# A change to a kernel

A Trainium2 kernel in raw Bass. Each change is traced through the code before it is run; then its result is given, and at the end why.

## The inputs

From the reference program:

~~~python
kernel_name = 'mk_xattn_ffn_d1_seqx_r8_e18c1c'
~~~

The reference program's inputs, by name, type and shape:

~~~text
x: float32 [8, 128, 256]
ctx_2048: float32 [8, 128, 256]
pos_BxS2: int32 [8, 128]
itok_BxS_4096_4607: int32 [8, 128]
L0_xattn_Wq: float32 [2048, 256]
L0_xattn_Wk: float32 [512, 256]
L0_xattn_Wv: float32 [512, 256]
L0_xattn_Wo: float32 [256, 2048]
L0_xattn_q_norm_w: float32 [128]
L0_xattn_k_norm_w: float32 [128]
L0_ffn_router_w: float32 [8, 256]
L0_ffn_down_w: float32 [8, 16, 256]
L0_ffn_up_w: float32 [8, 256, 16]
~~~

## The kernel

This version passes the check below. Parts that the changes do not touch are left out, as marked.

~~~python
import math
from contextlib import ExitStack
import concourse.bass as bass
from concourse import mybir
F32 = mybir.dt.float32
F32R = mybir.dt.float32r
I32 = mybir.dt.int32
ALU = mybir.AluOpType
ACT = mybir.ActivationFunctionType
AX = mybir.AxisListType
B, S, D = 8, 128, 256
HEADS, KV, HD = 16, 4, 128
REP = HEADS // KV
P = 128
DT = D // P
HALF = HD // 2
NE, NI = 8, 16
EI = NE * NI
GRP = REP * HD
KEYS = 2 * S
CH = DT * GRP
GROUPS = B * KV
RMS_EPS, LN_EPS = 1e-6, 1e-5
PAIR = 2 * KV
LOOP_FROM = PAIR + 1
LOOP_TO = GROUPS - PAIR + 1
TAIL_TO = GROUPS + KV + 1
MAGIC = 1.5 * 2.0 ** 23
TWO_PI = (6.28125, 0.0019350051879882812, 3.019916050561733e-07)
PI_F32 = 3.1415925
def after(engine, sem, count):
    if not (isinstance(count, int) and count <= 0):
        engine.wait_ge(sem, count)
def xattn_ffn(nc, x_d, ctxT_d, pos_d, w_d, norm_d, ffn_in_d, up_d, freq_d, out_d):
    x_rows = x_d.rearrange("b s d -> (b s) d")
    ctx_rows = ctxT_d.rearrange("b p n -> (b p) n")
    out_rows = out_d.rearrange("b s d -> (b s) d")
    with ExitStack() as ctx:
        def sb(name, shape, dt=F32):
            return ctx.enter_context(nc.sbuf_tensor(name, shape, dt))
        def sem(name):
            return ctx.enter_context(nc.semaphore(name))
# ... lines 43 to 45 left out
        ln_eps = sb("ln_eps", [P, 1])
        rms_eps = sb("rms_eps", [P, REP])
        half_pi = sb("half_pi", [P, 1])
        wK, wV, wQ, wO = 0, 1, 2, 6
        w_order = [wK, wQ, wV, wQ + 1, wQ + 2, wO, wQ + 3, wO + 1, wO + 2, wO + 3]
        RAW = 5
        w_raw = sb("w_raw", [P, RAW, CH])
# ... lines 53 to 58 left out
        freq = sb("freq", [P, HALF])
        pos_i = sb("pos_i", [P, 2 * B], I32)
        pos_f = sb("pos_f", [P, 2 * B])
        cos_t = sb("cos_t", [P, 2 * B * HALF])
        sin_t = sb("sin_t", [P, 2 * B * HALF])
        q_tab = [sb(f"q_tab{i}", [P, 2, 2, HALF]) for i in range(2)]
        k_tab = [sb(f"k_tab{i}", [P, 2, 2, 2, HALF]) for i in range(2)]
        x_ln = sb("x_ln", [P, D])
        x_res = sb("x_res", [P, D])
        x2 = sb("x2", [P, D])
        x_out = sb("x_out", [P, D])
        bn6 = sb("bn6", [P, 2, 6])
        mv = sb("mv", [P, 2, 2])
        ve = sb("ve", [P, 2])
        rstd = sb("rstd", [P, 2])
        xn = sb("xn", [P, D])
        xn2 = sb("xn2", [P, D])
        xT_hi = [sb(f"xT_hi{i}", [P, DT, P], F32R) for i in range(2)]
        xT_lo = [sb(f"xT_lo{i}", [P, DT, P], F32R) for i in range(2)]
        ctx_raw = sb("ctx_raw", [P, DT, P])
        cT_hi = sb("cT_hi", [P, DT, P], F32R)
        cT_lo = sb("cT_lo", [P, DT, P], F32R)
        kcos = sb("kcos", [P, KV, HD])
        ksin = sb("ksin", [P, KV, HD])
        krot = sb("krot", [P, KV, HD])
        krot_n = sb("krot_n", [P, KV, HD])
        kss = sb("kss", [P, KV])
# ... lines 86 to 88 left out
        kT_lo = [sb(f"kT_lo{i}", [P, KV, KEYS], F32R) for i in range(2)]
        v_hi = [sb(f"v_hi{i}", [P, 2, KV * HD], F32R) for i in range(2)]
        v_lo = [sb(f"v_lo{i}", [P, 2, KV * HD], F32R) for i in range(2)]
        qprod = sb("qprod", [P, 2, REP, HD])
        qcos, qsin = qprod[:, 0], qprod[:, 1]
        qrot = sb("qrot", [P, REP, HD])
# ... lines 95 to 97 left out
        qT_hi = sb("qT_hi", [P, REP, P], F32R)
        qT_lo = sb("qT_lo", [P, REP, P], F32R)
        smax = sb("smax", [P, REP])
        sbias = sb("sbias", [P, REP])
        probs = sb("probs", [P, REP, KEYS])
        turns = qprod[:, :, :, :].rearrange("p k h d -> p (k h d)")
        ang = probs[:, :, :].rearrange("p h n -> p (h n)")
        psums = sb("psums", [P, REP])
        rsums = sb("rsums", [P, REP])
# ... lines 107 to 110 left out
        x2T = sb("x2T", [P, DT, P])
# ... lines 112 to 124 left out
        def bank(name):
            return ctx.enter_context(nc.psum_tensor(name, [P, 512], F32))
        ps_q = bank("ps_q")
        ps_kv = bank("ps_kv")
        ps_tr = bank("ps_tr")
        ps_s = [bank("ps_s0"), bank("ps_s1")]
        ps_pT = [bank("ps_pT0"), bank("ps_pT1")]
        ps_att = ps_pT[1]
        ps_o = bank("ps_o")
        s_pos, s_small, s_xln, s_ctx, s_xres, s_store = (
            sem(n) for n in ("pos_loaded", "small_loaded", "xln_loaded", "ctx_loaded", "xres_loaded", "out_stored"))
        s_w = [sem(f"w_loaded{i}") for i in range(10)]
        s_norm = sem("norm_weights_loaded")
        s_const = sem("constants_made")
        s_whi, s_wlo_dve, s_wlo_pool = sem("w_hi_made"), sem("w_lo_dve"), sem("w_lo_pool")
        s_posf, s_ang, s_abs, s_trig = sem("pos_float"), sem("angles_made"), sem("abs_made"), sem("trig_made")
        s_dve = sem("dve_chain")
        s_pool = sem("pool_chain")
        s_qtab, s_ktab = sem("q_tables_made"), sem("k_tables_made")
# ... lines 144 to 147 left out
        s_xTps, s_xThi, s_xTlo = sem("xT_in_psum"), sem("xT_hi_made"), sem("xT_lo_made")
        s_chi, s_clo = sem("ctx_hi_made"), sem("ctx_lo_made")
        s_kvps, s_kprod, s_ksq = sem("kv_in_psum"), sem("k_products"), sem("k_squares")
        s_kadd, s_kve, s_krs, s_kn = sem("k_rotated"), sem("k_var_eps"), sem("k_rstd"), sem("k_normed")
        s_kTps, s_kThi, s_kTlo = sem("kT_in_psum"), sem("kT_hi_made"), sem("kT_lo_made")
        s_vhi, s_vlo = sem("v_hi_made"), sem("v_lo_made")
        s_qps, s_qprod, s_qsq = sem("q_in_psum"), sem("q_products"), sem("q_squares")
        s_qrot, s_qve, s_qscale = sem("q_rotated"), sem("q_var_eps"), sem("q_scale_made")
        s_qTps, s_qThi, s_qTlo = sem("qT_in_psum"), sem("qT_hi_made"), sem("qT_lo_made")
# ... lines 157 to 169 left out
        s_f = sem("ffn_chain")
        s_agTps, s_agT = sem("agT_in_psum"), sem("agT_made")
        s_y, s_out = sem("y_in_psum"), sem("out_made")
        w_late = [(wQ + 2, wO), (wQ + 3, wO + 1), (wO + 2,), (wO + 3,)]
        w_dve = {0: (wQ + 2, 5), 1: (wQ + 3, 7)}
        w_pool = {0: (wO, 6), 1: (wO + 1, 8), 2: (wO + 2, 9), 3: (wO + 3, 10)}
        def raw(c):
            return w_raw[:, w_order.index(c) % RAW, :]
        def pair_cols(j):
            return slice(j * 2 * P, (j + 1) * 2 * P)
        def flags(n):
            s, b = n % KV, n // KV
            return s, b, b % 2
        def run_slots(engine, slot):
            for n in range(LOOP_FROM):
                slot(n, n)
# ... lines 186 to 191 left out
        block = ctx.enter_context(nc.Block())
        @block.sync
        def _(sp):
            def load_ctx(r, first=False):
                sp.dma_start(ctx_raw[:, :, :], ctx_rows[r, :].rearrange("p (t n) -> p t n", t=DT)).then_inc(s_ctx, 16)
            def load_w(c):
                sp.dma_start(raw(c), w_d[c]).then_inc(s_w[c], 16)
            sp.dma_start(pos_i[:, :], pos_d).then_inc(s_pos, 16)
            sp.dma_start(freq[:, :], freq_d.partition_broadcast(P)).then_inc(s_pos, 16)
            sp.dma_start(x_ln[:, :], x_rows[0:P, :]).then_inc(s_xln, 16)
            load_ctx(slice(0, P))
            for c in w_order[:3]:
                load_w(c)
            sp.dma_start(norm_w[:, :, :, :].rearrange("p a h f -> p (a h f)"),
                         norm_d.partition_broadcast(P)).then_inc(s_norm, 16)
            for c in w_order[3:RAW]:
                load_w(c)
            sp.dma_start(ffn_in_w[:, :, :], ffn_in_d).then_inc(s_small, 16)
            sp.dma_start(up_w[:, :], up_d).then_inc(s_small, 16)
            sp.wait_ge(s_xn, KV)
            sp.dma_start(x_ln[:, :], x_rows[P:2 * P, :]).then_inc(s_xln, 16)
            sp.wait_ge(s_chi, KV)
            sp.wait_ge(s_clo, KV)
            load_ctx(slice(P, 2 * P))
            split_by = (s_wlo_pool, s_wlo_dve, s_wlo_pool, s_wlo_dve, s_wlo_dve)
            for c, split, count in zip(w_order[RAW:], split_by, (1, 1, 2, 2, 3)):
                sp.wait_ge(split, count)
                load_w(c)
            def step(g, b):
                row = g * (P // KV)
                def rows(ahead):
                    at = row + ahead * P
                    return slice(at, at + P) if isinstance(at, int) else bass.ds(at, P)
                if b + 2 < B:
                    sp.wait_ge(s_xn, g + 2 * KV)
                    sp.dma_start(x_ln[:, :], x_rows[rows(2), :]).then_inc(s_xln, 16)
                if b < B:
                    after(sp, s_x2, g)
                    sp.dma_start(x_res[:, :], x_rows[rows(0), :]).then_inc(s_xres, 16)
                if b + 2 < B:
                    sp.wait_ge(s_chi, g + 2 * KV)
                    sp.wait_ge(s_clo, g + 2 * KV)
                    load_ctx(rows(2))
                if b >= 2:
                    sp.wait_ge(s_out, g - KV)
                    sp.dma_start(out_rows[rows(-2), :], x_out[:, :]).then_inc(s_store, 16)
            for b in range(2):
                step(KV * b, b)
            with sp.Fori(0, B - 4) as turn:
                step(sp.snap(turn * KV + 2 * KV), 2)
            for b in range(B - 2, B + 2):
                step(KV * b, b)
            sp.wait_ge(s_store, 16 * B)
        @block.gpsimd
        def _(pool):
            g_ = nc.gpsimd
            count = [0]
            def link(ins):
                count[0] += 1
                ins.then_inc(s_pool, 1)
                pool.wait_ge(s_pool, count[0])
            g_.memset(neg_half[:, :], -0.5).then_inc(s_const, 1)
            g_.memset(ln_eps[:, :], LN_EPS)
            g_.memset(rms_eps[:, :], HD * RMS_EPS)
            g_.memset(half_pi[:, :], math.pi / 2).then_inc(s_const, 1)
            link(g_.memset(ident[:, :], 0.0))
            g_.affine_select(out=ident[:, :], in_=ident[:, :], compare_op=ALU.not_equal, fill=1.0, base=0,
                             pattern=[[-1, P]], channel_multiplier=1).then_inc(s_const, 1)
            link(g_.memset(earlier[:, :, :], 1.0))
            g_.affine_select(out=earlier[:, :, :], in_=earlier[:, :, :], compare_op=ALU.is_gt, fill=0.0, base=0,
                             pattern=[[1, NE], [-1, NE]], channel_multiplier=0).then_inc(s_const, 1)
            pool.wait_ge(s_const, 4)
            def ctx_lo(b16, b4):
                after(pool, s_ctx, b16)
                after(pool, s_chi, b4)
                g_.tensor_tensor(cT_lo[:, :, :], ctx_raw[:, :, :], cT_hi[:, :, :].bitcast(F32),
                                 ALU.subtract).then_inc(s_clo, KV)
            def w_lo_pool(c, n):
                pool.wait_ge(s_whi, n)
                g_.tensor_tensor(w_lo[:, c, :], raw(c), w_hi[:, c, :].bitcast(F32),
                                 ALU.subtract).then_inc(s_wlo_pool, 1)
            def tables(g, tile, dst, which, done, inc):
                at = g * (2 * HALF // KV) + tile * HALF
                cols = slice(at, at + HALF) if isinstance(at, int) else bass.ds(at, HALF)
                for kind, t, w in ((0, cos_t, norm_w), (1, sin_t, norm_sw)):
                    src = t[:, cols].unsqueeze(1).to_broadcast([P, 2, HALF])
                    g_.tensor_tensor(dst[:, kind, :, :], w[:, which, :, :], src, ALU.mult).then_inc(done, inc)
            def q_tables(g, p):
                tables(g, 1, q_tab[p], 0, s_qtab, KV // 2)
            def k_tables(g, p):
                for tile in range(2):
                    tables(g, tile, k_tab[p][:, tile], 1, s_ktab, KV // 4)
            def rsqrt(var, src, dst, done_add, done, eps, cols, n_add, step):
                g_.tensor_tensor(var, src, eps[:, 0:cols], ALU.add).then_inc(done_add, step)
                pool.wait_ge(done_add, n_add)
                g_.tensor_tensor(dst, var, neg_half[:, 0:cols], ALU.pow).then_inc(done, step)
            def ln1(g):
                pool.wait_ge(s_mv, g + KV)
                rsqrt(ve[:, 0:1], mv[:, 0, 1:2], rstd[:, 0:1], s_ve, s_rstd, ln_eps, 1, g + KV, KV)
            def rotate(out, c, s_):
                g_.tensor_tensor(out[:, :, 0:HALF], c[:, :, 0:HALF], s_[:, :, HALF:HD], ALU.add)
                return g_.tensor_tensor(out[:, :, HALF:HD], c[:, :, HALF:HD], s_[:, :, 0:HALF], ALU.add)
            def q_add(g):
                pool.wait_ge(s_qprod, g + 1)
                rotate(qrot, qcos, qsin).then_inc(s_qrot, 1)
            def q_scale(g):
                pool.wait_ge(s_qsq, g + 1)
                rsqrt(qve[:, :], qss[:, :], qscale[:, :], s_qve, s_qscale, rms_eps, REP, g + 1, 1)
            def k_unit(u):
                half = 2
                pool.wait_ge(s_kprod, u)
                rotate(krot, kcos, ksin).then_inc(s_kadd, half)
                pool.wait_ge(s_ksq, u)
                rsqrt(kve[:, :], kss[:, :], krs[:, :], s_kve, s_krs, rms_eps, KV, u, half)
                pool.wait_ge(s_kadd, u)
                pool.wait_ge(s_krs, u)
                g_.tensor_tensor(krot_n[:, :, :], krot[:, :, :],
                                 krs[:, :].unsqueeze(2).to_broadcast([P, KV, HD]), ALU.mult).then_inc(s_kn, half)
            def scale_probs(g):
                pool.wait_ge(s_rec[1], g + 1)
                g_.tensor_tensor(probs[:, 2:4, :], probs[:, 2:4, :],
                                 rsums[:, 2:4].unsqueeze(2).to_broadcast([P, 2, KEYS]), ALU.mult).then_inc(s_pn_pool, 1)
            ctx_lo(16, KV)
            w_lo_pool(wK, 1)
            ln1(0)
            w_lo_pool(wV, 3)
            pool.wait_ge(s_norm, 16)
            link(g_.tensor_scalar(norm_w[:, 1, :, :], norm_w[:, 1, :, :], math.sqrt(HD), 1.0, ALU.mult, ALU.mult))
            link(g_.tensor_scalar(norm_sw[:, :, 0, :], norm_w[:, :, 0, :], 1.0, 1.0, ALU.mult, ALU.mult))
            link(g_.tensor_scalar(norm_sw[:, :, 1, :], norm_w[:, :, 1, :], -1.0, 1.0, ALU.mult, ALU.mult))
            pool.wait_ge(s_trig, 2)
            k_tables(0, 0)
            q_tables(0, 0)
            k_unit(2)
            q_add(0)
            pool.wait_ge(s_kTps, 2)
            k_unit(4)
            q_scale(0)
            ln1(KV)
            pool.wait_ge(s_kvps, 3)
            ctx_lo(32, 2 * KV)
            k_tables(KV, 1)
            def slot(g, n):
                s, b, p = flags(n)
                if n + 1 < GROUPS:
                    q_add(g + 1)
                if n < GROUPS:
                    scale_probs(g)
                if s == 1 and 1 <= b <= B:
                    pool.wait_ge(s_mv2, g - s)
                    rsqrt(ve[:, 1:2], mv[:, 1, 1:2], rstd[:, 1:2], s_ve2, s_rstd2, ln_eps, 1, g - s, KV)
                if n + 1 < GROUPS:
                    q_scale(g + 1)
                if n in w_pool:
                    w_lo_pool(*w_pool[n])
                if s < 2 and b + 1 < B:
                    k_unit(g - s + KV + 2 * (s + 1))
                if s == 2 and b + 2 < B:
                    ln1(g - s + 2 * KV)
                if s == 2 and b + 1 < B:
                    q_tables(g - s + KV, 1 - p)
                if s == 2 and b + 2 < B:
                    k_tables(g - s + 2 * KV, p)
                if s == 3 and b + 2 < B:
                    pool.wait_ge(s_kvps, g - s + KV + 3)
                    ctx_lo((g - s + 3 * KV) * 4, g - s + 3 * KV)
            run_slots(pool, slot)
        @block.scalar
        def _(act):
            a_ = nc.scalar
            def copy(dst, src):
                return a_.activation(dst, src, ACT.Copy)
            def split_w(c):
                act.wait_ge(s_w[c], 16)
                copy(w_hi[:, c, :], raw(c)).then_inc(s_whi, 1)
            def ctx_hi(b16):
                act.wait_ge(s_ctx, b16)
                copy(cT_hi[:, :, :], ctx_raw[:, :, :]).then_inc(s_chi, KV)
            def x_hi(g, p):
                act.wait_ge(s_xTps, g + KV)
                copy(xT_hi[p][:, :, :].rearrange("p t n -> p (t n)"), ps_tr[:, 0:D]).then_inc(s_xThi, KV)
            def squares(ps, ss, done, inc):
                for h in range(REP):
                    head = ps[:, h * HD:(h + 1) * HD]
                    ins = a_.activation(head, head, ACT.Square,
                                        accum_out=ss[:, h:h + 1])
                ins.then_inc(done, inc)
            def q_squares(g):
                act.wait_ge(s_qprod, g + 1)
                squares(ps_q, qss, s_qsq, 1)
            def k_squares(u):
                act.wait_ge(s_kprod, u)
                squares(ps_kv, kss, s_ksq, 2)
            def v_high(g, p, tile):
                act.wait_ge(s_kvps, g + 3 + tile)
                copy(v_hi[p][:, tile, :], ps_kv[:, :]).then_inc(s_vhi, 2)
            def k_high(u, p, tile):
                act.wait_ge(s_kTps, u)
                copy(kT_hi[p][:, :, tile * S:(tile + 1) * S],
                     ps_tr[:, :].rearrange("p (h n) -> p h n", h=KV)).then_inc(s_kThi, 2)
            def q_high(g):
                act.wait_ge(s_qTps, g + 1)
                copy(qT_hi[:, :, :].rearrange("p h n -> p (h n)"), ps_tr[:, :]).then_inc(s_qThi, 1)
            def p_high(g, j):
                act.wait_ge(s_pTps[j], g + 1)
                copy(pT_hi[:, :, pair_cols(j)],
                     ps_pT[j][:, :].rearrange("p (t n) -> p t n", t=2)).then_inc(s_pThi[j], 1)
            ctx_hi(16)
            split_w(wK)
            act.wait_ge(s_ang, 1)
            a_.activation(sin_t[:, :], ang[:, :], ACT.Sin).then_inc(s_trig, 1)
            a_.activation(turns[:, :], ang[:, :], ACT.Abs).then_inc(s_abs, 1)
            act.wait_ge(s_abs, 1)
            act.wait_ge(s_const, 4)
            a_.activation(cos_t[:, :], turns[:, :], ACT.Sin, bias=half_pi[:, 0:1],
                          scale=-1.0).then_inc(s_trig, 1)
            x_hi(0, 0)
            split_w(wQ)
            split_w(wV)
            k_squares(2)
            q_squares(0)
            act.wait_ge(s_kve, 2)
            k_squares(4)
            v_high(0, 0, 0)
            k_high(2, 0, 0)
            v_high(0, 0, 1)
            k_high(4, 0, 1)
            q_high(0)
            split_w(wQ + 1)
            act.wait_ge(s_kvps, 3)
            ctx_hi(32)
            def slot(g, n):
                s, b, p = flags(n)
                if s == 3 and 1 <= b <= B:
                    act.wait_ge(s_lmax, g - s)
                    a_.activation(lexp[:, :], ps_kv[:, 0:NE], ACT.Exp, bias=lmax[:, 0:1], accum_out=lsum[:, 0:1])
                    a_.activation(htanh[:, :, :].rearrange("p e i -> p (e i)"), ps_kv[:, NE:NE + EI], ACT.Tanh,
                                  scale=0.5).then_inc(s_lact, KV)
                for h in range(REP):
                    if n < GROUPS:
                        if h % 2 == 0:
                            act.wait_ge(s_bias[h // 2], g + 1)
                        ins = a_.activation(probs[:, h, :], ps_s[h // 2][:, (h % 2) * KEYS:(h % 2 + 1) * KEYS],
                                            ACT.Exp, bias=sbias[:, h:h + 1], scale=qscale[:, h:h + 1],
                                            accum_out=psums[:, h:h + 1])
                        if h % 2:
                            ins.then_inc(s_exp[h // 2], 1)
                if s in (1, 2) and b + 1 < B:
                    k_high(g - s + KV + 2 * s, 1 - p, s - 1)
                if 1 <= n <= GROUPS:
                    act.wait_ge(s_att, g)
                    copy(aT_hi[:, :, :].rearrange("p h n -> p (h n)"), ps_att[:, :]).then_inc(s_ahi, 1)
                if s == 0 and 2 <= b <= B + 1:
                    act.wait_ge(s_agTps, g - KV)
                    copy(agT[:, :], ps_tr[:, 0:P]).then_inc(s_agT, KV)
                if s == 2 and b + 1 < B:
                    v_high(g - s + KV, 1 - p, 0)
                if n + 1 < GROUPS:
                    q_squares(g + 1)
                    q_high(g + 1)
                if n < GROUPS:
                    p_high(g, 0)
                if s < 2 and b + 1 < B:
                    k_squares(g - s + KV + 2 * (s + 1))
                if s == 3 and b + 1 < B:
                    v_high(g - s + KV, 1 - p, 1)
                if n < len(w_late):
                    for c in w_late[n]:
                        split_w(c)
                if n < GROUPS:
                    p_high(g, 1)
                if s == 0 and b + 1 < B:
                    x_hi(g + KV, 1 - p)
                if s == 1 and 1 <= b <= B:
                    act.wait_ge(s_x2Tps, g - s)
                    copy(x2T[:, :, :].rearrange("p t n -> p (t n)"), ps_tr[:, 0:D]).then_inc(s_x2T, KV)
                if s == 3 and b + 2 < B:
                    act.wait_ge(s_kvps, g - s + KV + 3)
                    ctx_hi((g - s + 3 * KV) * 4)
            run_slots(act, slot)
        @block.vector
        def _(dve):
            v_ = nc.vector
            count = [0]
            def link(ins):
                count[0] += 1
                ins.then_inc(s_dve, 1)
                dve.wait_ge(s_dve, count[0])
            def low(dst, src, hi):
                return v_.tensor_tensor(dst, src, hi.bitcast(F32), ALU.subtract)
            def split_w(c, n):
                dve.wait_ge(s_whi, n)
                low(w_lo[:, c, :], raw(c), w_hi[:, c, :]).then_inc(s_wlo_dve, 1)
            def ln1(g):
                dve.wait_ge(s_xln, (g + KV) * 4)
                v_.bn_stats(bn6[:, 0, :], x_ln[:, :]).then_inc(s_bn, KV)
            def ln1_moments(g):
                v_.bn_aggr(mv[:, 0, :], bn6[:, 0, :]).then_inc(s_mv, KV)
            def ln1_apply(g):
                dve.wait_ge(s_rstd, g + KV)
                v_.tensor_scalar(xn[:, :], x_ln[:, :], mv[:, 0, 0:1], rstd[:, 0:1],
                                 ALU.subtract, ALU.mult).then_inc(s_xn, KV)
            def x_low(g, p):
                dve.wait_ge(s_xThi, g + KV)
                low(xT_lo[p][:, :, :].rearrange("p t n -> p (t n)"), ps_tr[:, 0:D],
                    xT_hi[p][:, :, :].rearrange("p t n -> p (t n)")).then_inc(s_xTlo, KV)
            def products(ps, tab, c, s_):
                src = ps[:, :].rearrange("p (h d) -> p h d", h=REP)
                for kind, dst in ((0, c), (1, s_)):
                    t = tab[:, kind, :, :].rearrange("p a f -> p (a f)").unsqueeze(1).to_broadcast([P, REP, HD])
                    ins = v_.tensor_tensor(dst[:, :, :], src, t, ALU.mult)
                return ins
            def q_products(g, p):
                dve.wait_ge(s_qps, g + 1)
                products(ps_q, q_tab[p], qcos, qsin).then_inc(s_qprod, 1)
            def k_products(g, p, tile):
                dve.wait_ge(s_kvps, g + 1 + tile)
                products(ps_kv, k_tab[p][:, tile], kcos, ksin).then_inc(s_kprod, 2)
            def v_low(g, p, tile):
                dve.wait_ge(s_vhi, g + 2 * (tile + 1))
                low(v_lo[p][:, tile, :], ps_kv[:, :], v_hi[p][:, tile, :]).then_inc(s_vlo, 2)
            def k_low(u, p, tile):
                dve.wait_ge(s_kThi, u)
                low(kT_lo[p][:, :, tile * S:(tile + 1) * S], ps_tr[:, :].rearrange("p (h n) -> p h n", h=KV),
                    kT_hi[p][:, :, tile * S:(tile + 1) * S]).then_inc(s_kTlo, 2)
            def q_low(g):
                dve.wait_ge(s_qThi, g + 1)
                low(qT_lo[:, :, :].rearrange("p h n -> p (h n)"), ps_tr[:, :],
                    qT_hi[:, :, :].rearrange("p h n -> p (h n)")).then_inc(s_qTlo, 1)
            dve.wait_ge(s_pos, 32)
            link(v_.tensor_copy(pos_f[:, :], pos_i[:, :]))
            link(v_.tensor_tensor(ang[:, :].rearrange("p (t f) -> p t f", f=HALF), pos_f[:, :].unsqueeze(2).to_broadcast([P, 2 * B, HALF]),
                                  freq[:, :].unsqueeze(1).to_broadcast([P, 2 * B, HALF]), ALU.mult))
            ln1(0)
            dve.wait_ge(s_bn, KV)
            ln1_moments(0)
            link(v_.tensor_scalar(turns[:, :], ang[:, :], 1.0 / (2 * math.pi), MAGIC, ALU.mult, ALU.add))
            link(v_.tensor_scalar(turns[:, :], turns[:, :], MAGIC, None, ALU.subtract))
            for part in TWO_PI:
                link(v_.scalar_tensor_tensor(ang[:, :], turns[:, :], -part, ang[:, :], ALU.mult, ALU.add))
            v_.tensor_scalar(ang[:, :], ang[:, :], PI_F32, -PI_F32, ALU.min, ALU.max).then_inc(s_ang, 1)
            ln1_apply(0)
            x_low(0, 0)
            split_w(wQ, 2)
            dve.wait_ge(s_ktab, KV)
            dve.wait_ge(s_qtab, KV)
            k_products(0, 0, 0)
            q_products(0, 0)
            dve.wait_ge(s_kadd, 2)
            k_products(0, 0, 1)
            v_low(0, 0, 0)
            k_low(2, 0, 0)
            ln1(KV)
            dve.wait_ge(s_bn, 2 * KV)
            ln1_moments(KV)
            v_low(0, 0, 1)
            k_low(4, 0, 1)
            q_low(0)
            split_w(wQ + 1, 4)
            def slot(g, n):
                s, b, p = flags(n)
                if s == 3 and 1 <= b <= B:
                    dve.wait_ge(s_h, g - s)
                    v_.tensor_reduce(lmax[:, 0:1], ps_kv[:, 0:NE], AX.X, ALU.max, negate=True).then_inc(s_lmax, KV)
                if n < GROUPS:
                    for t in range(2):
                        dve.wait_ge(s_score[t], g + 1)
                        v_.tensor_reduce(smax[:, 2 * t:2 * t + 2],
                                         ps_s[t][:, :].rearrange("p (h n) -> p h n", h=2),
                                         AX.X, ALU.max, negate=True).then_inc(s_max[t], 1)
                if n < GROUPS:
                    dve.wait_ge(s_qscale, g + 1)
                    for t in range(2):
                        dve.wait_ge(s_max[t], g + 1)
                        pair = slice(2 * t, 2 * t + 2)
                        v_.tensor_tensor(sbias[:, pair], smax[:, pair], qscale[:, pair],
                                         ALU.mult).then_inc(s_bias[t], 1)
                gating = s == 3 and 1 <= b <= B
                if gating:
# ... lines 571 to 689 left out
        def _(pe):
            t_ = nc.tensor
            def three(out, l_hi, l_lo, r_hi, r_lo, first, last):
                t_.matmul(out, l_hi, r_lo, start=first, stop=False)
                t_.matmul(out, l_lo, r_hi, start=False, stop=False)
                return t_.matmul(out, l_hi, r_hi, start=False, stop=last)
            def flip(out, src):
                return t_.matmul(out, src, ident[:, :], is_transpose=True, start=True, stop=True)
            def project(ps, l_hi, l_lo, c):
                for t in range(DT):
                    cols = slice(t * GRP, (t + 1) * GRP)
                    ins = three(ps[:, :], l_hi[:, t, :], l_lo[:, t, :], w_hi[:, c, cols], w_lo[:, c, cols],
                                t == 0, t == DT - 1)
                return ins
            def x_flip(g):
                pe.wait_ge(s_xn, g + KV)
                for t in range(DT):
                    ins = flip(ps_tr[:, t * P:(t + 1) * P], xn[:, t * P:(t + 1) * P])
                ins.then_inc(s_xTps, KV)
            def queries(g, p, s):
                after(pe, s_qsq, g)
                project(ps_q, xT_hi[p], xT_lo[p], wQ + s).then_inc(s_qps, 1)
            def kv_unit(g, p, u):
                if u == 0:
                    pe.wait_ge(s_chi, g + KV)
                    pe.wait_ge(s_clo, g + KV)
                if u == 1:
                    pe.wait_ge(s_xTlo, g + KV)
                l_hi, l_lo = (cT_hi, cT_lo) if u % 2 == 0 else (xT_hi[p], xT_lo[p])
                project(ps_kv, l_hi, l_lo, wK if u < 2 else wV).then_inc(s_kvps, 1)
            def k_flip(u):
                pe.wait_ge(s_kn, u)
                for h in range(KV):
                    ins = flip(ps_tr[:, h * P:(h + 1) * P], krot_n[:, h, :])
                ins.then_inc(s_kTps, 2)
            def q_flip(g):
                pe.wait_ge(s_qrot, g + 1)
                for h in range(REP):
                    ins = flip(ps_tr[:, h * P:(h + 1) * P], qrot[:, h, :])
                ins.then_inc(s_qTps, 1)
            def scores(g, p, s):
                pe.wait_ge(s_qTlo, g + 1)
                for h in range(REP):
                    if h % 2 == 0:
                        after(pe, s_exp[h // 2], g)
                    ins = three(ps_s[h // 2][:, (h % 2) * KEYS:(h % 2 + 1) * KEYS], qT_hi[:, h, :], qT_lo[:, h, :],
                                kT_hi[p][:, s, :], kT_lo[p][:, s, :], True, True)
                    if h % 2:
                        ins.then_inc(s_score[h // 2], 1)
# ... lines 739 to 752 left out
            def output(g, s):
# ... lines 754 to 758 left out
                ins.then_inc(s_wo, 1)
            pe.wait_ge(s_const, 4)
            x_flip(0)
            pe.wait_ge(s_wlo_pool, 1)
            kv_unit(0, 0, 0)
            pe.wait_ge(s_wlo_dve, 1)
            pe.wait_ge(s_xTlo, KV)
            queries(0, 0, 0)
            pe.wait_ge(s_ksq, 2)
            kv_unit(0, 0, 1)
            pe.wait_ge(s_wlo_pool, 2)
            pe.wait_ge(s_ksq, 4)
            kv_unit(0, 0, 2)
            k_flip(2)
            pe.wait_ge(s_vlo, 2)
            kv_unit(0, 0, 3)
            pe.wait_ge(s_kTlo, 2)
            k_flip(4)
            pe.wait_ge(s_kTlo, 4)
            q_flip(0)
            def slot(g, n):
                s, b, p = flags(n)
                nxt = b + 1 < B
                if n < GROUPS:
                    if s == 0:
                        pe.wait_ge(s_kTlo, g + KV)
                    scores(g, p, s)
                if n + 1 < GROUPS:
                    if n < 3:
                        pe.wait_ge(s_wlo_dve, n + 2)
                    if s == 1 and b >= 2:
                        pe.wait_ge(s_out, g - s - KV)
                    queries(g + 1, p if s < 3 else 1 - p, (s + 1) % KV)
                if 1 <= n <= GROUPS:
                    if s == 1:
                        pe.wait_ge(s_vlo, g - s + KV)
                    values(g - 1, p if s > 0 else 1 - p, (s - 1) % KV)
                if s in (1, 2) and nxt:
                    if s == 1:
                        pe.wait_ge(s_xTlo, g - s + 2 * KV)
                    elif b > 0:
                        pe.wait_ge(s_x2T, g - s)
                    k_flip(g - s + KV + 2 * s)
                if s == 0 and 2 <= b <= B + 1:
                    pe.wait_ge(s_gate, g - KV)
                    flip(ps_tr[:, 0:P], act_g[:, :, :].rearrange("p e i -> p (e i)")).then_inc(s_agTps, KV)
                if nxt:
                    if s == 0:
# ... lines 807 to 865 left out
def kernel(**inputs):
# ... lines 867 to 869 left out
    def arr(name):
        return np.asarray(inputs[name])
    def heads_in(w):
        return w.reshape(-1, GRP, DT, P).transpose(0, 3, 2, 1).reshape(-1, P, CH)
# ... lines 874 to 878 left out
    freq = (np.float32(1.0) / np.float32(10000.0) ** (np.arange(0, HD, 2, dtype=np.float32) / np.float32(HD)))
# ... lines 880 to 891 left out
    args = [nc.dram_tensor(f"in_{name}", a.shape, mybir.dt.from_np(a.dtype), kind="ExternalInput").ap()
            for name, a in data.items()]
    args.append(nc.dram_tensor("out", (B, S, D), F32, kind="ExternalOutput").ap())
# ... lines 895 to 898 left out
~~~

## The check

Each version is built for the chip and then run in the instruction-level simulator with its race detector on. The run must end, and the outputs must be finite and agree with the reference within bounds. A version can fail by a data race, a semaphore race, a deadlock, NaN or inf, wrong values, a read of memory that it has not written, or a refusal by the build. The simulator fills memory that was never written with NaN and refuses most reads of bytes that still belong to an earlier tile.

## Change 1, to the kernel above

~~~diff
--- before.py
+++ after.py
@@ -46,6 +46,7 @@
         ln_eps = sb("ln_eps", [P, 1])
         rms_eps = sb("rms_eps", [P, REP])
         half_pi = sb("half_pi", [P, 1])
+        warm = sb("warm", [P, 2])
         wK, wV, wQ, wO = 0, 1, 2, 6
         w_order = [wK, wQ, wV, wQ + 1, wQ + 2, wO, wQ + 3, wO + 1, wO + 2, wO + 3]
         RAW = 5
@@ -65,14 +66,13 @@
         k_tab = [sb(f"k_tab{i}", [P, 2, 2, 2, HALF]) for i in range(2)]
         x_ln = sb("x_ln", [P, D])
         x_res = sb("x_res", [P, D])
-        x2 = sb("x2", [P, D])
-        x_out = sb("x_out", [P, D])
+        later_tokens = sb("later_tokens", [P, 3, D])
+        x2, xn2, x_out = (later_tokens[:, i, :] for i in range(3))
         bn6 = sb("bn6", [P, 2, 6])
         mv = sb("mv", [P, 2, 2])
         ve = sb("ve", [P, 2])
         rstd = sb("rstd", [P, 2])
         xn = sb("xn", [P, D])
-        xn2 = sb("xn2", [P, D])
         xT_hi = [sb(f"xT_hi{i}", [P, DT, P], F32R) for i in range(2)]
         xT_lo = [sb(f"xT_lo{i}", [P, DT, P], F32R) for i in range(2)]
         ctx_raw = sb("ctx_raw", [P, DT, P])
@@ -100,7 +100,6 @@
         smax = sb("smax", [P, REP])
         sbias = sb("sbias", [P, REP])
         probs = sb("probs", [P, REP, KEYS])
-        turns = qprod[:, :, :, :].rearrange("p k h d -> p (k h d)")
         ang = probs[:, :, :].rearrange("p h n -> p (h n)")
         psums = sb("psums", [P, REP])
         rsums = sb("rsums", [P, REP])
@@ -137,7 +136,8 @@
         s_norm = sem("norm_weights_loaded")
         s_const = sem("constants_made")
         s_whi, s_wlo_dve, s_wlo_pool = sem("w_hi_made"), sem("w_lo_dve"), sem("w_lo_pool")
-        s_posf, s_ang, s_abs, s_trig = sem("pos_float"), sem("angles_made"), sem("abs_made"), sem("trig_made")
+        s_posf, s_turns = sem("pos_float"), sem("later_turns_made")
+        s_ang, s_abs, s_trig = sem("angles_made"), sem("abs_made"), sem("trig_made")
         s_dve = sem("dve_chain")
         s_pool = sem("pool_chain")
         s_qtab, s_ktab = sem("q_tables_made"), sem("k_tables_made")
@@ -170,9 +170,24 @@
         s_f = sem("ffn_chain")
         s_agTps, s_agT = sem("agT_in_psum"), sem("agT_made")
         s_y, s_out = sem("y_in_psum"), sem("out_made")
-        w_late = [(wQ + 2, wO), (wQ + 3, wO + 1), (wO + 2,), (wO + 3,)]
+        w_late = [(wO, wQ + 3), (wO + 1,), (wO + 2,), (wO + 3,)]
         w_dve = {0: (wQ + 2, 5), 1: (wQ + 3, 7)}
         w_pool = {0: (wO, 6), 1: (wO + 1, 8), 2: (wO + 2, 9), 3: (wO + 3, 10)}
+        first_trig, later_trig = slice(0, 4 * HALF), slice(4 * HALF, 2 * B * HALF)
+        def turns(cols):
+            if cols == first_trig:
+                return x2T[:, :, :].rearrange("p t n -> p (t n)")
+            return later_tokens[:, :, :].rearrange("p i d -> p (i d)")
+        def angles(engine, cols):
+            tiles = slice(cols.start // HALF, cols.stop // HALF)
+            n = tiles.stop - tiles.start
+            yield engine.tensor_tensor(ang[:, cols].rearrange("p (t f) -> p t f", f=HALF),
+                                       pos_f[:, tiles].unsqueeze(2).to_broadcast([P, n, HALF]),
+                                       freq[:, :].unsqueeze(1).to_broadcast([P, n, HALF]), ALU.mult)
+            yield engine.tensor_scalar(turns(cols), ang[:, cols], 1.0 / (2 * math.pi), MAGIC, ALU.mult, ALU.add)
+        def rotate(engine, out, c, s_):
+            engine.tensor_tensor(out[:, :, 0:HALF], c[:, :, 0:HALF], s_[:, :, HALF:HD], ALU.add)
+            return engine.tensor_tensor(out[:, :, HALF:HD], c[:, :, HALF:HD], s_[:, :, 0:HALF], ALU.add)
         def raw(c):
             return w_raw[:, w_order.index(c) % RAW, :]
         def pair_cols(j):
@@ -192,7 +207,7 @@
         block = ctx.enter_context(nc.Block())
         @block.sync
         def _(sp):
-            def load_ctx(r, first=False):
+            def load_ctx(r):
                 sp.dma_start(ctx_raw[:, :, :], ctx_rows[r, :].rearrange("p (t n) -> p t n", t=DT)).then_inc(s_ctx, 16)
             def load_w(c):
                 sp.dma_start(raw(c), w_d[c]).then_inc(s_w[c], 16)
@@ -200,11 +215,10 @@
             sp.dma_start(freq[:, :], freq_d.partition_broadcast(P)).then_inc(s_pos, 16)
             sp.dma_start(x_ln[:, :], x_rows[0:P, :]).then_inc(s_xln, 16)
             load_ctx(slice(0, P))
-            for c in w_order[:3]:
-                load_w(c)
+            load_w(w_order[0])
             sp.dma_start(norm_w[:, :, :, :].rearrange("p a h f -> p (a h f)"),
                          norm_d.partition_broadcast(P)).then_inc(s_norm, 16)
-            for c in w_order[3:RAW]:
+            for c in w_order[1:RAW]:
                 load_w(c)
             sp.dma_start(ffn_in_w[:, :, :], ffn_in_d).then_inc(s_small, 16)
             sp.dma_start(up_w[:, :], up_d).then_inc(s_small, 16)
@@ -213,8 +227,8 @@
             sp.wait_ge(s_chi, KV)
             sp.wait_ge(s_clo, KV)
             load_ctx(slice(P, 2 * P))
-            split_by = (s_wlo_pool, s_wlo_dve, s_wlo_pool, s_wlo_dve, s_wlo_dve)
-            for c, split, count in zip(w_order[RAW:], split_by, (1, 1, 2, 2, 3)):
+            split_by = ((s_wlo_dve, 1), (s_wlo_pool, 1), (s_wlo_dve, 2), (s_wlo_pool, 2), (s_wlo_dve, 3))
+            for c, (split, count) in zip(w_order[RAW:], split_by):
                 sp.wait_ge(split, count)
                 load_w(c)
             def step(g, b):
@@ -261,6 +275,7 @@
             g_.affine_select(out=earlier[:, :, :], in_=earlier[:, :, :], compare_op=ALU.is_gt, fill=0.0, base=0,
                              pattern=[[1, NE], [-1, NE]], channel_multiplier=0).then_inc(s_const, 1)
             pool.wait_ge(s_const, 4)
+            half = 2
             def ctx_lo(b16, b4):
                 after(pool, s_ctx, b16)
                 after(pool, s_chi, b4)
@@ -288,33 +303,34 @@
             def ln1(g):
                 pool.wait_ge(s_mv, g + KV)
                 rsqrt(ve[:, 0:1], mv[:, 0, 1:2], rstd[:, 0:1], s_ve, s_rstd, ln_eps, 1, g + KV, KV)
-            def rotate(out, c, s_):
-                g_.tensor_tensor(out[:, :, 0:HALF], c[:, :, 0:HALF], s_[:, :, HALF:HD], ALU.add)
-                return g_.tensor_tensor(out[:, :, HALF:HD], c[:, :, HALF:HD], s_[:, :, 0:HALF], ALU.add)
             def q_add(g):
                 pool.wait_ge(s_qprod, g + 1)
-                rotate(qrot, qcos, qsin).then_inc(s_qrot, 1)
+                rotate(g_, qrot, qcos, qsin).then_inc(s_qrot, 1)
             def q_scale(g):
                 pool.wait_ge(s_qsq, g + 1)
                 rsqrt(qve[:, :], qss[:, :], qscale[:, :], s_qve, s_qscale, rms_eps, REP, g + 1, 1)
-            def k_unit(u):
-                half = 2
-                pool.wait_ge(s_kprod, u)
-                rotate(krot, kcos, ksin).then_inc(s_kadd, half)
+            def k_norm(u):
                 pool.wait_ge(s_ksq, u)
                 rsqrt(kve[:, :], kss[:, :], krs[:, :], s_kve, s_krs, rms_eps, KV, u, half)
                 pool.wait_ge(s_kadd, u)
                 pool.wait_ge(s_krs, u)
                 g_.tensor_tensor(krot_n[:, :, :], krot[:, :, :],
                                  krs[:, :].unsqueeze(2).to_broadcast([P, KV, HD]), ALU.mult).then_inc(s_kn, half)
+            def k_unit(u):
+                pool.wait_ge(s_kprod, u)
+                rotate(g_, krot, kcos, ksin).then_inc(s_kadd, half)
+                k_norm(u)
             def scale_probs(g):
                 pool.wait_ge(s_rec[1], g + 1)
                 g_.tensor_tensor(probs[:, 2:4, :], probs[:, 2:4, :],
                                  rsums[:, 2:4].unsqueeze(2).to_broadcast([P, 2, KEYS]), ALU.mult).then_inc(s_pn_pool, 1)
-            ctx_lo(16, KV)
-            w_lo_pool(wK, 1)
+            pool.wait_ge(s_posf, 1)
+            pool.wait_ge(s_pos, 32)
+            for ins in angles(g_, later_trig):
+                link(ins)
+            g_.tensor_scalar(turns(later_trig), turns(later_trig), MAGIC, 1.0,
+                             ALU.subtract, ALU.mult).then_inc(s_turns, 1)
             ln1(0)
-            w_lo_pool(wV, 3)
             pool.wait_ge(s_norm, 16)
             link(g_.tensor_scalar(norm_w[:, 1, :, :], norm_w[:, 1, :, :], math.sqrt(HD), 1.0, ALU.mult, ALU.mult))
             link(g_.tensor_scalar(norm_sw[:, :, 0, :], norm_w[:, :, 0, :], 1.0, 1.0, ALU.mult, ALU.mult))
@@ -322,15 +338,15 @@
             pool.wait_ge(s_trig, 2)
             k_tables(0, 0)
             q_tables(0, 0)
-            k_unit(2)
-            q_add(0)
-            pool.wait_ge(s_kTps, 2)
-            k_unit(4)
+            w_lo_pool(wQ, 2)
+            k_norm(2)
+            k_norm(4)
             q_scale(0)
+            w_lo_pool(wQ + 1, 4)
             ln1(KV)
+            k_tables(KV, 1)
             pool.wait_ge(s_kvps, 3)
             ctx_lo(32, 2 * KV)
-            k_tables(KV, 1)
             def slot(g, n):
                 s, b, p = flags(n)
                 if n + 1 < GROUPS:
@@ -342,19 +358,21 @@
                     rsqrt(ve[:, 1:2], mv[:, 1, 1:2], rstd[:, 1:2], s_ve2, s_rstd2, ln_eps, 1, g - s, KV)
                 if n + 1 < GROUPS:
                     q_scale(g + 1)
-                if n in w_pool:
-                    w_lo_pool(*w_pool[n])
                 if s < 2 and b + 1 < B:
                     k_unit(g - s + KV + 2 * (s + 1))
                 if s == 2 and b + 2 < B:
                     ln1(g - s + 2 * KV)
                 if s == 2 and b + 1 < B:
                     q_tables(g - s + KV, 1 - p)
+                if n == 2:
+                    pool.wait_ge(s_trig, 4)
                 if s == 2 and b + 2 < B:
                     k_tables(g - s + 2 * KV, p)
                 if s == 3 and b + 2 < B:
                     pool.wait_ge(s_kvps, g - s + KV + 3)
                     ctx_lo((g - s + 3 * KV) * 4, g - s + 3 * KV)
+                if n in w_pool:
+                    w_lo_pool(*w_pool[n])
             run_slots(pool, slot)
         @block.scalar
         def _(act):
@@ -379,45 +397,51 @@
             def q_squares(g):
                 act.wait_ge(s_qprod, g + 1)
                 squares(ps_q, qss, s_qsq, 1)
-            def k_squares(u):
+            def k_squares(u, ps=ps_kv):
                 act.wait_ge(s_kprod, u)
-                squares(ps_kv, kss, s_ksq, 2)
-            def v_high(g, p, tile):
+                squares(ps, kss, s_ksq, 2)
+            def v_high(g, p, tile, ps=ps_kv):
                 act.wait_ge(s_kvps, g + 3 + tile)
-                copy(v_hi[p][:, tile, :], ps_kv[:, :]).then_inc(s_vhi, 2)
-            def k_high(u, p, tile):
+                copy(v_hi[p][:, tile, :], ps[:, :]).then_inc(s_vhi, 2)
+            def k_high(u, p, tile, ps=ps_tr):
                 act.wait_ge(s_kTps, u)
                 copy(kT_hi[p][:, :, tile * S:(tile + 1) * S],
-                     ps_tr[:, :].rearrange("p (h n) -> p h n", h=KV)).then_inc(s_kThi, 2)
-            def q_high(g):
+                     ps[:, :].rearrange("p (h n) -> p h n", h=KV)).then_inc(s_kThi, 2)
+            def q_high(g, ps=ps_tr):
                 act.wait_ge(s_qTps, g + 1)
-                copy(qT_hi[:, :, :].rearrange("p h n -> p (h n)"), ps_tr[:, :]).then_inc(s_qThi, 1)
+                copy(qT_hi[:, :, :].rearrange("p h n -> p (h n)"), ps[:, :]).then_inc(s_qThi, 1)
+            def trig(cols, n):
+                act.wait_ge(s_ang, n)
+                a_.activation(sin_t[:, cols], ang[:, cols], ACT.Sin).then_inc(s_trig, 1)
+                a_.activation(turns(cols), ang[:, cols], ACT.Abs).then_inc(s_abs, 1)
+                act.wait_ge(s_abs, n)
+                a_.activation(cos_t[:, cols], turns(cols), ACT.Sin, bias=half_pi[:, 0:1],
+                              scale=-1.0).then_inc(s_trig, 1)
             def p_high(g, j):
                 act.wait_ge(s_pTps[j], g + 1)
                 copy(pT_hi[:, :, pair_cols(j)],
                      ps_pT[j][:, :].rearrange("p (t n) -> p t n", t=2)).then_inc(s_pThi[j], 1)
+            act.wait_ge(s_const, 4)
+            a_.activation(warm[:, 0:1], half_pi[:, :], ACT.Sin)
             ctx_hi(16)
+            trig(first_trig, 1)
             split_w(wK)
-            act.wait_ge(s_ang, 1)
-            a_.activation(sin_t[:, :], ang[:, :], ACT.Sin).then_inc(s_trig, 1)
-            a_.activation(turns[:, :], ang[:, :], ACT.Abs).then_inc(s_abs, 1)
-            act.wait_ge(s_abs, 1)
-            act.wait_ge(s_const, 4)
-            a_.activation(cos_t[:, :], turns[:, :], ACT.Sin, bias=half_pi[:, 0:1],
-                          scale=-1.0).then_inc(s_trig, 1)
             x_hi(0, 0)
             split_w(wQ)
             split_w(wV)
+            split_w(wQ + 1)
+            split_w(wQ + 2)
             k_squares(2)
+            act.wait_ge(s_kve, 2)
+            k_squares(4, ps_s[0])
             q_squares(0)
-            act.wait_ge(s_kve, 2)
-            k_squares(4)
-            v_high(0, 0, 0)
             k_high(2, 0, 0)
-            v_high(0, 0, 1)
-            k_high(4, 0, 1)
-            q_high(0)
-            split_w(wQ + 1)
+            v_high(0, 0, 0, ps_s[1])
+            q_high(0, ps_pT[1])
+            v_high(0, 0, 1, ps_pT[0])
+            k_high(4, 0, 1, ps_o)
+            trig(later_trig, 2)
+            a_.activation(warm[:, 1:2], half_pi[:, :], ACT.Exp)
             act.wait_ge(s_kvps, 3)
             ctx_hi(32)
             def slot(g, n):
@@ -504,50 +528,68 @@
             def q_products(g, p):
                 dve.wait_ge(s_qps, g + 1)
                 products(ps_q, q_tab[p], qcos, qsin).then_inc(s_qprod, 1)
-            def k_products(g, p, tile):
+            def k_products(g, p, tile, ps=ps_kv):
                 dve.wait_ge(s_kvps, g + 1 + tile)
-                products(ps_kv, k_tab[p][:, tile], kcos, ksin).then_inc(s_kprod, 2)
-            def v_low(g, p, tile):
+                products(ps, k_tab[p][:, tile], kcos, ksin).then_inc(s_kprod, 2)
+            def v_low(g, p, tile, ps=ps_kv):
                 dve.wait_ge(s_vhi, g + 2 * (tile + 1))
-                low(v_lo[p][:, tile, :], ps_kv[:, :], v_hi[p][:, tile, :]).then_inc(s_vlo, 2)
-            def k_low(u, p, tile):
+                low(v_lo[p][:, tile, :], ps[:, :], v_hi[p][:, tile, :]).then_inc(s_vlo, 2)
+            def k_low(u, p, tile, ps=ps_tr):
                 dve.wait_ge(s_kThi, u)
-                low(kT_lo[p][:, :, tile * S:(tile + 1) * S], ps_tr[:, :].rearrange("p (h n) -> p h n", h=KV),
+                low(kT_lo[p][:, :, tile * S:(tile + 1) * S], ps[:, :].rearrange("p (h n) -> p h n", h=KV),
                     kT_hi[p][:, :, tile * S:(tile + 1) * S]).then_inc(s_kTlo, 2)
-            def q_low(g):
+            def q_low(g, ps=ps_tr):
                 dve.wait_ge(s_qThi, g + 1)
-                low(qT_lo[:, :, :].rearrange("p h n -> p (h n)"), ps_tr[:, :],
+                low(qT_lo[:, :, :].rearrange("p h n -> p (h n)"), ps[:, :],
                     qT_hi[:, :, :].rearrange("p h n -> p (h n)")).then_inc(s_qTlo, 1)
+            def subtract_turns(cols, part):
+                link(v_.scalar_tensor_tensor(ang[:, cols], turns(cols), -part, ang[:, cols], ALU.mult, ALU.add))
+            def clamp(cols):
+                v_.tensor_scalar(ang[:, cols], ang[:, cols], PI_F32, -PI_F32, ALU.min, ALU.max).then_inc(s_ang, 1)
             dve.wait_ge(s_pos, 32)
-            link(v_.tensor_copy(pos_f[:, :], pos_i[:, :]))
-            link(v_.tensor_tensor(ang[:, :].rearrange("p (t f) -> p t f", f=HALF), pos_f[:, :].unsqueeze(2).to_broadcast([P, 2 * B, HALF]),
-                                  freq[:, :].unsqueeze(1).to_broadcast([P, 2 * B, HALF]), ALU.mult))
+            v_.tensor_copy(pos_f[:, :], pos_i[:, :]).then_inc(s_posf, 1)
+            dve.wait_ge(s_posf, 1)
+            for ins in angles(v_, first_trig):
+                link(ins)
+            link(v_.tensor_scalar(turns(first_trig), turns(first_trig), MAGIC, None, ALU.subtract))
+            for part in TWO_PI:
+                subtract_turns(first_trig, part)
+            clamp(first_trig)
             ln1(0)
             dve.wait_ge(s_bn, KV)
             ln1_moments(0)
-            link(v_.tensor_scalar(turns[:, :], ang[:, :], 1.0 / (2 * math.pi), MAGIC, ALU.mult, ALU.add))
-            link(v_.tensor_scalar(turns[:, :], turns[:, :], MAGIC, None, ALU.subtract))
-            for part in TWO_PI:
-                link(v_.scalar_tensor_tensor(ang[:, :], turns[:, :], -part, ang[:, :], ALU.mult, ALU.add))
-            v_.tensor_scalar(ang[:, :], ang[:, :], PI_F32, -PI_F32, ALU.min, ALU.max).then_inc(s_ang, 1)
+            dve.wait_ge(s_chi, KV)
+            low(cT_lo[:, :, :], ctx_raw[:, :, :], cT_hi[:, :, :]).then_inc(s_clo, KV)
+            split_w(wK, 1)
             ln1_apply(0)
             x_low(0, 0)
-            split_w(wQ, 2)
+            split_w(wV, 3)
+            dve.wait_ge(s_turns, 1)
+            subtract_turns(later_trig, TWO_PI[0])
             dve.wait_ge(s_ktab, KV)
+            k_products(0, 0, 0)
+            dve.wait_ge(s_kprod, 2)
+            rotate(v_, krot, kcos, ksin).then_inc(s_kadd, 2)
+            dve.wait_ge(s_kadd, 2)
+            k_products(0, 0, 1, ps_s[0])
             dve.wait_ge(s_qtab, KV)
-            k_products(0, 0, 0)
             q_products(0, 0)
-            dve.wait_ge(s_kadd, 2)
-            k_products(0, 0, 1)
-            v_low(0, 0, 0)
+            dve.wait_ge(s_qprod, 1)
+            rotate(v_, qrot, qcos, qsin).then_inc(s_qrot, 1)
+            dve.wait_ge(s_kprod, 4)
+            dve.wait_ge(s_kn, 2)
+            rotate(v_, krot, kcos, ksin).then_inc(s_kadd, 2)
             k_low(2, 0, 0)
+            subtract_turns(later_trig, TWO_PI[1])
+            v_low(0, 0, 0, ps_s[1])
+            q_low(0, ps_pT[1])
+            subtract_turns(later_trig, TWO_PI[2])
+            clamp(later_trig)
+            v_low(0, 0, 1, ps_pT[0])
+            k_low(4, 0, 1, ps_o)
             ln1(KV)
             dve.wait_ge(s_bn, 2 * KV)
             ln1_moments(KV)
-            v_low(0, 0, 1)
-            k_low(4, 0, 1)
-            q_low(0)
-            split_w(wQ + 1, 4)
             def slot(g, n):
                 s, b, p = flags(n)
                 if s == 3 and 1 <= b <= B:
@@ -709,23 +751,23 @@
             def queries(g, p, s):
                 after(pe, s_qsq, g)
                 project(ps_q, xT_hi[p], xT_lo[p], wQ + s).then_inc(s_qps, 1)
-            def kv_unit(g, p, u):
+            def kv_unit(g, p, u, ps=ps_kv):
                 if u == 0:
                     pe.wait_ge(s_chi, g + KV)
                     pe.wait_ge(s_clo, g + KV)
                 if u == 1:
                     pe.wait_ge(s_xTlo, g + KV)
                 l_hi, l_lo = (cT_hi, cT_lo) if u % 2 == 0 else (xT_hi[p], xT_lo[p])
-                project(ps_kv, l_hi, l_lo, wK if u < 2 else wV).then_inc(s_kvps, 1)
-            def k_flip(u):
+                project(ps, l_hi, l_lo, wK if u < 2 else wV).then_inc(s_kvps, 1)
+            def k_flip(u, ps=ps_tr):
                 pe.wait_ge(s_kn, u)
                 for h in range(KV):
-                    ins = flip(ps_tr[:, h * P:(h + 1) * P], krot_n[:, h, :])
+                    ins = flip(ps[:, h * P:(h + 1) * P], krot_n[:, h, :])
                 ins.then_inc(s_kTps, 2)
-            def q_flip(g):
+            def q_flip(g, ps=ps_tr):
                 pe.wait_ge(s_qrot, g + 1)
                 for h in range(REP):
-                    ins = flip(ps_tr[:, h * P:(h + 1) * P], qrot[:, h, :])
+                    ins = flip(ps[:, h * P:(h + 1) * P], qrot[:, h, :])
                 ins.then_inc(s_qTps, 1)
             def scores(g, p, s):
                 pe.wait_ge(s_qTlo, g + 1)
@@ -759,23 +801,19 @@
                 ins.then_inc(s_wo, 1)
             pe.wait_ge(s_const, 4)
             x_flip(0)
+            pe.wait_ge(s_wlo_dve, 1)
+            kv_unit(0, 0, 0)
+            kv_unit(0, 0, 1, ps_s[0])
             pe.wait_ge(s_wlo_pool, 1)
-            kv_unit(0, 0, 0)
-            pe.wait_ge(s_wlo_dve, 1)
-            pe.wait_ge(s_xTlo, KV)
             queries(0, 0, 0)
-            pe.wait_ge(s_ksq, 2)
-            kv_unit(0, 0, 1)
-            pe.wait_ge(s_wlo_pool, 2)
+            pe.wait_ge(s_wlo_dve, 2)
+            kv_unit(0, 0, 2, ps_s[1])
+            kv_unit(0, 0, 3, ps_pT[0])
+            k_flip(2)
+            q_flip(0, ps_pT[1])
+            k_flip(4, ps_o)
             pe.wait_ge(s_ksq, 4)
-            kv_unit(0, 0, 2)
-            k_flip(2)
             pe.wait_ge(s_vlo, 2)
-            kv_unit(0, 0, 3)
-            pe.wait_ge(s_kTlo, 2)
-            k_flip(4)
-            pe.wait_ge(s_kTlo, 4)
-            q_flip(0)
             def slot(g, n):
                 s, b, p = flags(n)
                 nxt = b + 1 < B
@@ -784,7 +822,9 @@
                         pe.wait_ge(s_kTlo, g + KV)
                     scores(g, p, s)
                 if n + 1 < GROUPS:
-                    if n < 3:
+                    if n == 0:
+                        pe.wait_ge(s_wlo_pool, 2)
+                    elif n < 3:
                         pe.wait_ge(s_wlo_dve, n + 2)
                     if s == 1 and b >= 2:
                         pe.wait_ge(s_out, g - s - KV)
~~~

### Trace

1. Hunks in order.
- New `warm` [P,2].
- `x2`, `xn2`, `x_out` become slices of `later_tokens` [P,3,D].
- The `turns` alias of `qprod` is removed.
- New `s_turns`; `s_posf` comes into use.
- `w_late` is shifted. New `first_trig` (0:256), `later_trig` (256:1024), `turns(cols)` on `x2T` or `later_tokens`, `angles`, `rotate`.
- SP: norm load earlier; `split_by` rewritten.
- Pool: `k_norm` split out; prologue takes the later angles and the `wQ`, `wQ+1` lows; `s_trig` wait at n == 2; `w_lo_pool` moves to the slot's end.
- ACT: `ps` parameters, `trig`, warm activations, reordered prologue.
- DVE: first angles, `cT_lo`, `wK`, `wV` lows, rotations, reordered prologue.
- PE: prologue spread over `ps_s[0]`, `ps_s[1]`, `ps_pT[0]`, `ps_pT[1]`, `ps_o`; the n == 0 wait becomes `s_wlo_pool, 2`.

2. Shapes and legality. `x2T` is DT·P = 256 columns, equal to `first_trig`; `later_tokens` is 768, equal to `later_trig`. Both are F32. Pool's new operands are all SBUF. DVE `rotate` inputs start at partition 0. `warm` reads `half_pi` after `s_const, 4`, and its two columns are disjoint.

3. Weight counts. `s_whi` order on ACT: wK 1, wQ 2, wV 3, wQ+1 4, wQ+2 5, then slots: wO 6, wQ+3 7, wO+1 8, wO+2 9, wO+3 10. This matches `w_dve` (5, 7), `w_pool` (6, 8, 9, 10) and the prologue calls. `s_wlo_dve`: wK 1, wV 2, wQ+2 3, wQ+3 4. `s_wlo_pool`: wQ 1, wQ+1 2, wO 3. Raw slot reuse: wO over wK (dve 1), wQ+3 over wQ (pool 1), wO+1 over wV (dve 2), wO+2 over wQ+1 (pool 2), wO+3 over wQ+2 (dve 3). All five fit `split_by`. PE: n=0 needs wQ+1 (pool 2), n=1 wQ+2 (dve 3), n=2 wQ+3 (dve 4). Correct. The lines using `w_dve` and the wO waits ahead of `output` are left out.

4. First angles. DVE links each step; `clamp` makes `s_ang` 1; ACT `trig(first_trig, 1)` waits for it. Can Abs overwrite `x2T` while DVE still reads it? The subtractions are linked before `clamp`, so no. Columns 0:256 are tiles 0–3, which serve `k_tables(0,0)`, `q_tables(0,0)`, `k_tables(KV,1)` (at = 4·32 = 128, up to 256) and the n=2 `q_tables(4)` (192:256). `k_tables(8)` starts at 256 and sits behind `pool.wait_ge(s_trig, 4)`. Closed.

5. Later angles. Pool waits `s_posf`, `s_pos 32`, links, then raises `s_turns`; DVE waits on it before the first subtraction. `clamp(later_trig)` gives `s_ang` 2. `ang` is `probs`: slot 0's Exp into `probs[:,1..3]` overwrites what the later Sin and Abs read. `act.wait_ge(s_abs, 2)` sits after both. The Trainium skill (PSUM — Partial Sum Buffer) states ScalarE's queue is strict FIFO, and Abs is confirmed complete. The reader left open is the cos activation on `later_tokens`; the writers of `x2`/`xn2` are left out, and they depend on attention output that follows ACT's later increments.

6. K rotations on DVE. `k_products(0,0,0)` → `s_kprod` 2 → rotate → `s_kadd` 2 → waited before `k_products(0,0,1)` overwrites `kcos`. The second rotate waits `s_kprod 4` and `s_kn 2`, so Pool's first read of `krot` is done. `k_squares(4, ps_s[0])` waits `s_kprod 4` and `s_kve 2`. In order.

7. `krot_n`. Writers and readers as printed: Pool `k_norm(2)` writes it, `s_kn` 2; PE `k_flip(2)` reads all four heads, `s_kTps` 2; Pool `k_norm(4)` writes it again. The removed block held `pool.wait_ge(s_kTps, 2)` between the two units. Does another wait replace it? `k_norm(4)` waits `s_ksq 4`, `s_kve 4`, `s_kadd 4`, `s_krs 4`.
- `s_ksq` 4 comes from ACT `k_squares(4)`, which precedes `k_high(2,0,0)`, ACT's first `s_kTps` wait. ACT's earlier waits reach PE only through `s_xTps`, `s_kvps` 2 (via `s_kprod`).
- `s_kadd` 4 comes from DVE's second rotate, which precedes `k_low(2,0,0)`. DVE's earlier waits on PE are `s_kvps` 2 and `s_qps` 1, all raised before `k_flip(2)`.
- `s_kve`, `s_krs` are Pool's own.
No chain leads from `k_flip(2)` to the second write. The Trainium skill (Trainium Architecture — The Big Picture) states engines order each other only through semaphores. PE's read of `krot_n` and Pool's overwrite are unordered on every schedule. PE also has two V projections, behind `s_wlo_dve, 2`, ahead of `k_flip(2)`.

8. Banks in the PE prologue. `k_flip(2)` writes `ps_tr` after `kv_unit(0,0,1)` waited `s_xTlo` 4, which follows `x_hi`. The other banks get their first write. Slot 0 `scores` writes `ps_s[0]` after `s_ksq 4`, and `ps_s[1]` after `s_vlo 2` (`v_low` waits `v_high`). `s_kTlo` 4 comes from DVE's `k_low(4)`, after `v_low(0,0,1)` and `q_low`, covering `ps_pT[0]`, `ps_pT[1]`, `ps_o`, `ps_tr` readers. `ps_kv` readers finished by `s_ksq`. These close.

9. Deadlock? ACT `split_w(wQ+2)` needs only the initial loads. DVE `s_ktab` 4 needs Pool `ln1(0)` (DVE moments, earlier) and `s_trig 2`. Pool `w_lo_pool(wQ,2)` needs `x_hi`, which needs `ln1_apply`, which needs Pool `ln1(0)`, earlier. `k_norm(4)` needs `s_kadd 4`, which needs `s_qps` 1, which needs pool low 1, earlier. ACT `trig(later,2)` needs DVE `clamp(later)`, which needs `v_high(0,0,0)` and `q_high`, both earlier on ACT. DVE `v_low(0,0,1)` needs `v_high(0,0,1)`, before `trig`. In the slots, Pool's `w_lo_pool(wO,6)` ends slot 0, and ACT's `split_w(wQ+3)` needs only pool low 1. No cycle found.

10. `k_tables(KV,1)` now precedes `s_kvps 3`; `k_tab[1]` has no earlier reader. `s_ktab` increments past 4 follow `k_norm(4)`, after DVE's wait at 4. `ctx_lo(32, 8)` overwrites `cT_lo` after `s_kvps 3` and `s_chi` 8; `s_clo` 8 therefore follows DVE's 4.

11. Weighing. Counts, banks and shapes close and no cycle appears. The one fault that follows from printed lines is step 7: Pool's second write of `krot_n` in `k_norm(4)` against PE's transposes in `k_flip(2)`, lacking any ordering edge, met in the prologue. Wrong keys could follow but the race detector should report first. The forecast is a data race on `krot_n`.

Verdict before the run: it fails with a data race (chance of passing: 6 in 100).

### Result

The version failed with a data race.

~~~text
RaceCondition: Single-core race (core 0)
WRITE(krot_n) without proper synchronization with prior op READ(krot_n) which is PE instruction #33, but this WRITE is only synchronized with PE instructions through #20.
Prior Instruction I-2567 :  PE Matmult wait:S[k_normed]>=2 out=[dt.float32@ps_tr_set:[[512, 128], [1, 128]]] in=[dt.float32@ident_set:[[128, 128], [1, 128]], dt.float32@krot_n_set:[[512, 128], [1, 128]]] start_tensor_calc=True stop_tensor_calc=True is_transpose=True tile_size=(128, 128) tile_position=(0, 0) 
Current Instruction I-202 :  PL TensorTensor out=[dt.float32@krot_n_set:[[512, 128], [1, 512]]] in=[dt.float32@krot_set:[[512, 128], [1, 512]], dt.float32@krs_set:[[4, 128], [1, 4], [0, 128]]] op=AluOpType.mult  update:S[k_normed]+=2
~~~

## Trying a fix

Step 7 found it. PE #33, the read, is the first transpose of `k_flip(2)`; I-202 is `k_norm(4)`'s write of `krot_n`. That write is ordered only behind PE #20, the end of `queries(0, 0, 0)`. The dropped `pool.wait_ge(s_kTps, 2)` must return between the units.

~~~diff
--- before.py
+++ after.py
@@ -341,4 +341,5 @@
             w_lo_pool(wQ, 2)
             k_norm(2)
+            pool.wait_ge(s_kTps, 2)
             k_norm(4)
             q_scale(0)
~~~

`s_kTps` reaches 2 only after all four transposes of `k_flip(2)`, so Pool's second write of `krot_n` follows every read. No cycle arises: `k_flip(2)` needs `s_kn` 2, `s_wlo_pool` 1 and `s_wlo_dve` 2, all raised without `k_norm(4)`. The next increment of `s_kTps` needs `s_kn` 4, after this wait. What remains is a second fault that this one hid, likely in left-out slot code that touches `later_tokens`, `kcos` or `qprod`. Chance of passing: 77 in 100.

The patched version passed the check.

The run confirms that the wait closes the race on `krot_n`, and the second fault that the forecast feared in left-out slot code did not appear; the patched version was not run on a chip. The patch cures the fault. It gives up one overlap: Pool's add and power for the second key tile, which do not touch `krot_n`, now also wait for `k_flip(2)`, queued behind two V projections.

## Why change 1 failed

Engines are ordered only by semaphores, as the page named in step 7 has it, so a write has to wait, directly or through a chain of waits, on an increment that follows another engine's earlier read. Before the change, `pool.wait_ge(s_kTps, 2)` ahead of `k_unit(4)` gave that order.

A chip is exposed too: if Pool runs ahead, `k_flip(2)` transposes second-tile keys into tile 0 (not run).

The trace in hindsight. Step 7 decided it, and it holds: it followed each wait of the second write back to PE.

Step 8 holds at "`ps_kv` readers finished by `s_ksq`": in the prologue `v_high` and `v_low` no longer read that bank, and its readers there, `k_products(0, 0, 0)` and `k_squares(2)`, are done by `s_ksq` 4.

Steps 3 and 5 rested on left-out lines: the users of `w_dve`, the wO waits ahead of `output`, and the writers of `x2` and `xn2`. The patched version keeps those lines and passed, which settles both doubts for the simulator only. The trace named no second fault, and none appeared.

To carry over. When a change drops a wait between two writes of a buffer that another engine reads in between, trace each remaining wait at or ahead of the second write back to the reading engine. At least one of them must reach an increment that comes after that engine's last read of the old data.
